# Transformer layer with cross-attention, tree-path causal attention and product-key top-k experts

A Trainium2 kernel in raw Bass, and a series of changes to it. Each change is traced through the code, then its result is given.

The kernel handles 4096 tokens as NT = 32 tiles of 128 rows. For each tile the attention steps compute a cross-attention and a causal attention over tree-path features, and the experts steps pick the top ten product-key experts per head and add their output. `run` overlaps the two halves: the attention of tile t is interleaved with the experts of tile t - 1, in an order fixed per engine by strings such as `DVE_ORDER`, with the first attention ahead of the loop and the last experts behind it. Every buffer (`x`, `c0`, `cT`, `x3`, `y`, the halves of `psA` and `psF`) has a single copy that is reused from tile to tile. Only explicit semaphores order the engines and the DMAs, with wait counts computed from the tile number.

## The inputs

The reference program's inputs, by name, type and shape:

~~~text
x: float32 [64, 64, 128]
ctx_768: float32 [64, 128, 96]
L0_xattn_Wq: float32 [128, 1024]
L0_xattn_Wk: float32 [96, 1024]
L0_xattn_Wv: float32 [96, 1024]
L0_xattn_Wo: float32 [1024, 128]
L0_xattn_bo: float32 [128]
L0_attn_Wp: float32 [128, 80]
L0_attn_bp: float32 [80]
L0_attn_Wv: float32 [128, 128]
L0_attn_Wo: float32 [128, 128]
L0_ffn_Wq: float32 [128, 256]
L0_ffn_bq: float32 [256]
L0_ffn_K1: float32 [32, 16]
L0_ffn_K2: float32 [32, 16]
L0_ffn_W_up: float32 [8192, 128]
L0_ffn_W_down: float32 [8192, 128]
~~~

## The kernel

This version passes the check below.

~~~python
from contextlib import ExitStack
import numpy as np
import concourse.bass as bass
from concourse import mybir
B, N, D = 64, 64, 128
M, CD = 128, 96
XH, XD = 16, 64
AH, DEPTH, AD = 16, 5, 8
NF = 2 ** DEPTH
FH, NSQ, TOPK, DQH = 8, 32, 10, 16
NE = NSQ * NSQ
PAIR = 2 * N
NT = B * N // PAIR
XHP = XH // 2
EC = NE // 128
NQ = 2 * FH
DROPPED = -3.0e38
FLOOR = -30000.0
CAND = [(TOPK + 1) // (i + 1) for i in range(TOPK + 1)]
NCAND = sum(CAND)
def build(nc, a):
    f32, f16 = mybir.dt.float32, mybir.dt.float16
    ALU, ACT, AX = mybir.AluOpType, mybir.ActivationFunctionType, mybir.AxisListType
    ctx = ExitStack()
    with ctx:
        def sb(name, shape, dt=f32):
            return ctx.enter_context(nc.sbuf_tensor(name, shape, dt))
        def sem(name):
            return ctx.enter_context(nc.semaphore(name))
        ident = sb("ident", [128, 128])
        ident16 = sb("ident16", [128, 128], f16)
        sel = sb("sel", [128, NE], f16)
        cmask = sb("cmask", [128, N])
        rootc = sb("rootc", [128, 1])
        ones = sb("ones", [1, 128])
        halfneg = sb("halfneg", [128, 1])
        wqT = sb("wqT", [128, XHP, D])
        wkT = sb("wkT", [128, XHP, CD])
        wvT = sb("wvT", [128, XHP, CD])
        wo = sb("wo", [128, XHP, D])
        bo = sb("bo", [1, D])
        wp = sb("wp", [D, AH * DEPTH])
        bp = sb("bp", [1, AH * DEPTH])
        awv = sb("awv", [D, D])
        awo = sb("awo", [D, D])
        fwqT = sb("fwqT", [128, 2, D])
        fbqT = sb("fbqT", [128, 2])
        keys = sb("keys", [128, 4, 2 * NSQ])
        wdT = sb("wdT", [D, NE])
        wup = sb("wup", [128, EC, D])
        qk = sb("qk", [D, XH, CD])
        vo = sb("vo", [CD, XH, D])
        fqk = sb("fqk", [D, FH * 2 * NSQ])
        fbk = sb("fbk", [1, FH * 2 * NSQ])
        x = sb("x", [128, D])
        c0 = sb("c0", [M, 2, CD])
        cT = sb("cT", [CD, 2, M])
        st = sb("st", [128, 6])
        mv = sb("mv", [128, 2])
        rstd = sb("rstd", [128, 1])
        xn = sb("xn", [128, D])
        xnT = sb("xnT", [D, 128])
        tT = sb("tT", [CD, 2, XH, N])
        negmax = sb("negmax", [128, 2, XHP])
        rowsum = sb("rowsum", [128, 2, XHP])
        rrow = sb("rrow", [128, 2, XHP])
        p = sb("p", [128, 2, XHP, M])
        pT = sb("pT", [M, 2, XH * N])
        uT = sb("uT", [CD, XH, 2, N])
        x2 = sb("x2", [128, D])
        st2 = sb("st2", [128, 6])
        mv2 = sb("mv2", [128, 2])
        rstd2 = sb("rstd2", [128, 1])
        xn2 = sb("xn2", [128, D])
        xn2T = sb("xn2T", [D, 128])
        alpha = sb("alpha", [128, AH, DEPTH])
        feat = sb("feat", [128, AH, NF])
        featT = sb("featT", [128, 4, 128])
        vblk = sb("vblk", [128, AH, 2, AD + 1])
        ap_ = sb("ap_", [128, 4, 4, N])
        am = sb("am", [128, 4, 4, N])
        arz = sb("arz", [N, AH, 2])
        actx = sb("actx", [N, 2, AH * AD])
        actxT = sb("actxT", [D, 128])
        x3 = sb("x3", [128, D])
        st3 = sb("st3", [128, 6])
        mv3 = sb("mv3", [128, 2])
        rstd3 = sb("rstd3", [128, 1])
        xn3 = sb("xn3", [128, D])
        xn3T = sb("xn3T", [D, 128])
        top = sb("top", [128, NQ, 16])
        tops = sb("tops", [128, NQ, 16])
        u = sb("u", [128, NQ, NSQ])
        u2 = sb("u2", [128, NQ, NSQ])
        us = sb("us", [128, FH, 2, 2 * NSQ], f16)
        usT = sb("usT", [128, FH, 128], f16)
        cand = sb("cand", [128, FH, NCAND])
        cand2 = sb("cand2", [128, FH, NCAND])
        best = sb("best", [128, FH, 16])
        cut = sb("cut", [128, FH])
        ebest = sb("ebest", [128, FH, TOPK])
        z = sb("z", [128, FH])
        rz = sb("rz", [128, FH])
        gh = sb("gh", [128, NE])
        ew = sb("ew", [128, 2, NE])
        mw = sb("mw", [128, 2, NE])
        wsum = sb("wsum", [128, NE])
        g = sb("g", [128, NE])
        gT = sb("gT", [128, EC, 128])
        y = sb("y", [128, D])
        psA = ctx.enter_context(nc.psum_tensor("psA", [128, 4, 512], f32))
        psF = ctx.enter_context(nc.psum_tensor("psF", [128, 4, 512], f32))
        a0 = psA[:, 0:2, :].rearrange("p a b -> p (a b)")
        a1 = psA[:, 2:4, :].rearrange("p a b -> p (a b)")
        f0 = psF[:, 0:2, :].rearrange("p a b -> p (a b)")
        f1 = psF[:, 2:4, :].rearrange("p a b -> p (a b)")
        aslot = [a0, a1]
        fslot = [f0, f1]
        names = """wload cload consts setup_ps setup_sb
            x_in c_in out_done
            dve_x dve_f pool_x var1 rstd1 xn_ready xnT_ps xnT_sb tT_ps tT0_sb tT1_sb
            sc_ps max_done exp_done rrow_done norm_done pT_ps pT_sb u_ps u0_sb u1_sb xo_ps x2_ready
            var2 rstd2_s xn2_ready xn2T_ps xn2T_sb pv_ps alpha_done v_sb feat_ready featT_ps featT_sb
            sim_ps sime am_done actx_ps actx_ready actxT_ps actxT_sb ao_ps var3 rstd3_s xn3_ready
            xn3T_ps xn3T_sb key_ps h_ps us_ready usT_ps usT_sb gelu_done best_ready ebest_done
            s_ps ew_done mw_done wsum_ready g_ready gT_ps gT_sb y_ps y_ready""".split()
        s = {n: sem(n) for n in names}
        loads = ctx.enter_context(nc.semaphore("loads"))
        block = ctx.enter_context(nc.Block())
        WEIGHTS = [(ident, a["ident"]), (ident16, a["ident16"]), (sel, a["sel"]), (cmask, a["cmask"]),
                   (rootc, a["rootc"]),
                   (wqT, a["wqT"].rearrange("(c p) d -> p c d", p=128)),
                   (wkT, a["wkT"].rearrange("(c p) d -> p c d", p=128)),
                   (wvT, a["wvT"].rearrange("(c p) d -> p c d", p=128)),
                   (wo, a["wo"].rearrange("(c p) d -> p c d", p=128)),
                   (bo, a["bo"]), (wp, a["wp"]), (bp, a["bp"]), (awv, a["awv"]), (awo, a["awo"]),
                   (fwqT, a["fwqT"].rearrange("(c p) d -> p c d", p=128)),
                   (fbqT, a["fbqT"]), (keys, a["keys"]), (wdT, a["wdT"]),
                   (wup, a["wup"].rearrange("(c p) d -> p c d", p=128))]
        xt = a["x"].rearrange("(t p) d -> t p d", p=128)
        ct = a["c"].rearrange("(t b) m c -> t m b c", b=2)
        ctT = a["cT"].rearrange("(t b) c m -> t c b m", b=2)
        yt = a["y"].rearrange("(t p) d -> t p d", p=128)
        def alternate(attention, experts, order):
            ia, ie = iter(attention), iter(experts)
            for k in order:
                yield next(ia) if k == "a" else next(ie)
        def run(eng, attention, experts, order, begin):
            assert order.count("a") == len(attention) and order.count("e") == len(experts)
            begin(0, None)
            for step in attention:
                step(0)
            def turn(t):
                begin(t, t - 1)
                for k, step in zip(order, alternate(attention, experts, order)):
                    step(t if k == "a" else t - 1)
            turn(1)
            with eng.Fori(2, NT) as t:
                turn(t)
            begin(None, NT - 1)
            for step in experts:
                step(NT - 1)
        def wait_past(eng, sm, count):
            if not (isinstance(count, int) and count <= 0):
                eng.wait_ge(sm, count)
        @block.sync
        def _(sp):
            for dst, src in WEIGHTS:
                sp.dma_start(dst[:], src).then_inc(s["wload"], 16)
            def load(t):
                sp.dma_start(x[:], xt[t]).then_inc(s["x_in"], 16)
                sp.dma_start(c0[:], ct[t]).then_inc(s["c_in"], 16)
                sp.dma_start(cT[:], ctT[t]).then_inc(s["c_in"], 16)
            load(0)
            with sp.Fori(1, NT) as t:
                sp.wait_ge(s["x2_ready"], t)
                sp.nop(nofuse=True)
                sp.wait_ge(s["u_ps"], 2 * t)
                sp.nop(nofuse=True)
                load(t)
                sp.wait_ge(s["y_ready"], t)
                sp.nop(nofuse=True)
                sp.dma_start(yt[t - 1], y[:]).then_inc(s["out_done"], 16)
            sp.wait_ge(s["y_ready"], NT)
            sp.dma_start(yt[NT - 1], y[:]).then_inc(s["out_done"], 16)
            sp.wait_ge(s["out_done"], 16 * NT)
        @block.tensor
        def _(pe):
            pe.wait_ge(s["wload"], 16 * len(WEIGHTS))
            pe.wait_ge(s["consts"], 1)
            def setup_round(n, mms):
                if n >= 1:
                    pe.wait_ge(s["setup_sb"], n)
                for out, lhsT, rhs in mms:
                    mm = pe.matmul(out, lhsT, rhs, start=True, stop=True)
                mm.then_inc(s["setup_ps"], 1)
            for j in range(4):
                mms = []
                for i in range(4):
                    h = 4 * j + i
                    r = 64 * (h % 2)
                    mms.append((psA[:, h % 2 + 2 * (j % 2), (i // 2) * CD:(i // 2 + 1) * CD],
                                wqT[r:r + 64, h // 2, :], wkT[r:r + 64, h // 2, :]))
                setup_round(j, mms)
            for j in range(4):
                mms = []
                for i in range(4):
                    h = 4 * j + i
                    r = 64 * (h % 2)
                    mms.append((psA[0:CD, h % 2 + 2 * (j % 2), (i // 2) * D:(i // 2 + 1) * D],
                                wvT[r:r + 64, h // 2, :], wo[r:r + 64, h // 2, :]))
                setup_round(4 + j, mms)
            kflat = keys[:].rearrange("p g i -> p (g i)")
            setup_round(8, [(f0[:, 256 * c:256 * c + 256], fwqT[:, c, :], kflat) for c in range(2)])
            setup_round(9, [(f1[0:1, 256 * c:256 * c + 256], fbqT[:, c:c + 1], kflat) for c in range(2)])
            pe.wait_ge(s["setup_sb"], 10)
            def xn_turn(t):
                pe.wait_ge(s["xn_ready"], t + 1)
                wait_past(pe, s["xn3_ready"], t)
                pe.transpose(a0[:, 0:128], xn[:], ident[:]).then_inc(s["xnT_ps"], 1)
            def queries(half):
                def step(t):
                    pe.wait_ge(s["xnT_sb"], t + 1)
                    wait_past(pe, s["actxT_sb"], t)
                    for i in range(8):
                        mm = pe.matmul(aslot[1 - half][0:CD, i * 128:i * 128 + 128], qk[:, 8 * half + i, :],
                                       xnT[:], start=True, stop=True)
                    mm.then_inc(s["tT_ps"], 1)
                return step
            def scores(b):
                def step(t):
                    pe.wait_ge(s["tT0_sb"], t + 1)
                    pe.wait_ge(s["tT1_sb"], t + 1)
                    pe.wait_ge(s["c_in"], 32 * (t + 1))
                    for k in range(XHP):
                        mm = pe.matmul(aslot[1 - b][:, k * M:k * M + M],
                                       tT[:, b, 2 * k:2 * k + 2, :].rearrange("c h q -> c (h q)"),
                                       cT[:, b, :], start=True, stop=True)
                    mm.then_inc(s["sc_ps"], 1)
                return step
            def probs_turn(b):
                def step(t):
                    pe.wait_ge(s["norm_done"], 2 * t + 1 + b)
                    for k in range(XHP):
                        mm = pe.transpose(aslot[1 - b][:, k * 128:k * 128 + 128], p[:, b, k, :], ident[:])
                    mm.then_inc(s["pT_ps"], 1)
                return step
            def mix(b):
                def step(t):
                    pe.wait_ge(s["pT_sb"], 2 * t + 1 + b)
                    for j in range(2):
                        mm = pe.matmul(aslot[1 - b][0:CD, j * 512:j * 512 + 512], c0[:, b, :],
                                       pT[:, b, j * 512:j * 512 + 512], start=True, stop=True)
                    mm.then_inc(s["u_ps"], 1)
                return step
            def cross_out(t):
                pe.wait_ge(s["u0_sb"], t + 1)
                pe.wait_ge(s["u1_sb"], t + 1)
                pe.matmul(a1[:, 0:D], ones[:], bo[:], start=True, stop=False)
                for h in range(XH):
                    mm = pe.matmul(a1[:, 0:D], uT[:, h, :, :].rearrange("c b q -> c (b q)"), vo[:, h, :],
                                   start=False, stop=(h == XH - 1))
                mm.then_inc(s["xo_ps"], 1)
            def xn2_turn(t):
                pe.wait_ge(s["xn2_ready"], t + 1)
                pe.transpose(a0[:, 0:128], xn2[:], ident[:]).then_inc(s["xn2T_ps"], 1)
            def paths_values(t):
                pe.wait_ge(s["xn2T_sb"], t + 1)
                pe.matmul(a1[:, 0:AH * DEPTH], ones[:], bp[:], start=True, stop=False)
                pe.matmul(a1[:, 0:AH * DEPTH], xn2T[:], wp[:], start=False, stop=True)
                pe.matmul(a1[:, 128:256], xn2T[:], awv[:], start=True, stop=True).then_inc(s["pv_ps"], 1)
            def feat_turn(t):
                pe.wait_ge(s["feat_ready"], t + 1)
                ff = feat[:].rearrange("p (c r) f -> p c (r f)", c=4)
                for c in range(4):
                    mm = pe.transpose(a0[:, c * 128:c * 128 + 128], ff[:, c, :], ident[:])
                mm.then_inc(s["featT_ps"], 1)
            def similarity(t):
                pe.wait_ge(s["featT_sb"], t + 1)
                pe.wait_ge(s["alpha_done"], t + 1)
                pe.wait_ge(s["v_sb"], 2 * (t + 1))
                for c in range(4):
                    for b in range(2):
                        for r in range(4):
                            ft = featT[32 * r:32 * r + 32, c, N * b:N * b + N]
                            mm = pe.matmul(psA[N * b:N * b + N, r, c * N:c * N + N], ft, ft,
                                           start=True, stop=True, tile_position=(32 * r, N * b))
                mm.then_inc(s["sim_ps"], 1)
            def tree_mix(t):
                pe.wait_ge(s["am_done"], t + 1)
                for h in range(AH):
                    mm = pe.matmul(a0[0:N, h * 18:h * 18 + 18], am[:, h % 4, h // 4, :],
                                   vblk[:, h, :, :].rearrange("p b d -> p (b d)"), start=True, stop=True)
                mm.then_inc(s["actx_ps"], 1)
            def tree_turn(t):
                pe.wait_ge(s["actx_ready"], t + 1)
                pe.nop(nofuse=True)
                for b in range(2):
                    mm = pe.transpose(a1[:, b * N:b * N + N], actx[:, b, :], ident[0:N, 0:N])
                mm.then_inc(s["actxT_ps"], 1)
            def tree_out(t):
                pe.wait_ge(s["actxT_sb"], t + 1)
                pe.matmul(a0[:, 0:D], actxT[:], awo[:], start=True, stop=True).then_inc(s["ao_ps"], 1)
            def xn3_turn(t):
                pe.wait_ge(s["xn3_ready"], t + 1)
                wait_past(pe, s["gT_sb"], t)
                pe.transpose(f0[:, 0:128], xn3[:], ident[:]).then_inc(s["xn3T_ps"], 1)
            def key_scores(t):
                pe.wait_ge(s["xn3T_sb"], t + 1)
                wait_past(pe, s["y_ready"], t)
                pe.matmul(f1[:, 0:512], ones[:], fbk[:], start=True, stop=False)
                pe.matmul(f1[:, 0:512], xn3T[:], fqk[:], start=False, stop=True).then_inc(s["key_ps"], 1)
            def hidden(t):
                for j in range(2):
                    mm = pe.matmul(f0[:, j * 512:j * 512 + 512], xn3T[:], wdT[:, j * 512:j * 512 + 512],
                                   start=True, stop=True)
                mm.then_inc(s["h_ps"], 1)
            f1h = psF[:, 2, :].bitcast(f16)
            def keys_turn(t):
                pe.wait_ge(s["us_ready"], t + 1)
                for h in range(FH):
                    mm = pe.transpose(f1h[:, h * 128:h * 128 + 128], us[:, h, :, :].rearrange("p a b -> p (a b)"),
                                      ident16[:])
                mm.then_inc(s["usT_ps"], 1)
            def sums(h):
                def step(t):
                    if h == 0:
                        pe.wait_ge(s["usT_sb"], t + 1)
                        pe.wait_ge(s["gelu_done"], t + 1)
                    elif h >= 2:
                        pe.wait_ge(s["mw_done"], FH * t + h - 1)
                    for j in range(2):
                        mm = pe.matmul(fslot[h % 2][:, j * 512:j * 512 + 512], usT[:, h, :],
                                       sel[:, j * 512:j * 512 + 512], start=True, stop=True)
                    mm.then_inc(s["s_ps"], 1)
                return step
            def g_turn(t):
                pe.wait_ge(s["g_ready"], t + 1)
                for c in range(EC):
                    mm = pe.transpose(f0[:, c * 128:c * 128 + 128], g[:, c * 128:c * 128 + 128], ident[:])
                mm.then_inc(s["gT_ps"], 1)
            def experts_out(t):
                pe.wait_ge(s["gT_sb"], t + 1)
                for c in range(EC):
                    mm = pe.matmul(f1[:, 0:D], gT[:, c, :], wup[:, c, :], start=(c == 0), stop=(c == EC - 1))
                mm.then_inc(s["y_ps"], 1)
            attention = [xn_turn, queries(0), queries(1), scores(0), scores(1), probs_turn(0), probs_turn(1),
                         mix(0), mix(1), cross_out, xn2_turn, paths_values, feat_turn, similarity, tree_mix,
                         tree_turn, tree_out]
            experts = [xn3_turn, key_scores, hidden, keys_turn] + [sums(h) for h in range(FH)] + [g_turn, experts_out]
            run(pe, attention, experts, PE_ORDER, lambda ta, te: None)
        @block.scalar
        def _(act):
            for j in range(4):
                act.wait_ge(s["setup_ps"], j + 1)
                act.activation(qk[:, 4 * j:4 * j + 4, :].rearrange("p (i e) c -> p e i c", e=2),
                               psA[:, 2 * (j % 2):2 * (j % 2) + 2, 0:2 * CD].rearrange("p e (i c) -> p e i c", i=2),
                               ACT.Copy, scale=float(XD) ** -0.5).then_inc(s["setup_sb"], 1)
            for j in range(4):
                act.wait_ge(s["setup_ps"], j + 5)
                act.activation(vo[:, 4 * j:4 * j + 4, :].rearrange("p (i e) c -> p e i c", e=2),
                               psA[0:CD, 2 * (j % 2):2 * (j % 2) + 2, 0:2 * D].rearrange("p e (i c) -> p e i c", i=2),
                               ACT.Copy).then_inc(s["setup_sb"], 1)
            act.wait_ge(s["setup_ps"], 9)
            act.activation(fqk[:], f0[:, 0:512], ACT.Copy).then_inc(s["setup_sb"], 1)
            act.wait_ge(s["setup_ps"], 10)
            act.activation(fbk[:], f1[0:1, 0:512], ACT.Copy).then_inc(s["setup_sb"], 1)
            def copy_step(waits, out, in_, signal, scale=None):
                def step(t):
                    for name, per, k in waits:
                        act.wait_ge(s[name], t * per + k)
                    if scale is None:
                        act.activation(out, in_, ACT.Copy).then_inc(s[signal], 1)
                    else:
                        act.activation(out, in_, ACT.Identity, scale=scale, bias=0.0).then_inc(s[signal], 1)
                return step
            take_xnT = copy_step([("xnT_ps", 1, 1)], xnT[:], a0[:, 0:128], "xnT_sb")
            take_tT = copy_step([("tT_ps", 2, 1)], tT[:, :, 0:8, :].rearrange("c b h q -> c h b q"),
                                a1[0:CD, :].rearrange("c (h b q) -> c h b q", h=8, b=2), "tT0_sb")
            def exps(b):
                def step(t):
                    act.wait_ge(s["max_done"], 2 * t + 1 + b)
                    for k in range(XHP):
                        ins = act.activation(p[:, b, k, :], aslot[1 - b][:, k * M:k * M + M], ACT.Exp,
                                             bias=negmax[:, b, k:k + 1], accum_out=rowsum[:, b, k:k + 1])
                    ins.then_inc(s["exp_done"], 1)
                return step
            def take_pT(b):
                return copy_step([("pT_ps", 2, 1 + b)], pT[:, b, :], aslot[1 - b][:, :], "pT_sb")
            def take_u(b):
                return copy_step([("u_ps", 2, 1 + b)], uT[:, :, b, :],
                                 aslot[1 - b][0:CD, :].rearrange("c (h q) -> c h q", h=XH), f"u{b}_sb")
            take_xn2T = copy_step([("xn2T_ps", 1, 1)], xn2T[:], a0[:, 0:128], "xn2T_sb")
            def alphas(t):
                act.wait_ge(s["pv_ps"], t + 1)
                act.activation(alpha[:].rearrange("p h d -> p (h d)"), a1[:, 0:AH * DEPTH], ACT.Tanh,
                               scale=0.5).then_inc(s["alpha_done"], 1)
                for b in range(2):
                    act.activation(vblk[N * b:N * b + N, :, b, 0:AD],
                                   a1[N * b:N * b + N, 128:256].rearrange("p (h d) -> p h d", h=AH),
                                   ACT.Copy).then_inc(s["v_sb"], 1)
            take_featT = copy_step([("featT_ps", 1, 1)], featT[:].rearrange("p c t -> p (c t)"), a0[:, 0:512],
                                   "featT_sb", scale=rootc[:, 0:1])
            def tree_exp(t):
                act.wait_ge(s["sim_ps"], t + 1)
                act.activation(ap_[:].rearrange("p r c q -> p r (c q)"), psA[:, :, 0:256], ACT.Exp)\
                   .then_inc(s["sime"], 1)
            take_actxT = copy_step([("actxT_ps", 1, 1)], actxT[:], a1[:, 0:128], "actxT_sb")
            take_xn3T = copy_step([("xn3T_ps", 1, 1)], xn3T[:], f0[:, 0:128], "xn3T_sb")
            def gelu(t):
                act.wait_ge(s["h_ps"], t + 1)
                act.activation(gh[:], f0[:, :], ACT.Gelu).then_inc(s["gelu_done"], 1)
            take_usT = copy_step([("usT_ps", 1, 1)], usT[:].rearrange("p h t -> p (h t)"),
                                 psF[:, 2, :].bitcast(f16), "usT_sb")
            def exp_best(t):
                act.wait_ge(s["best_ready"], t + 1)
                act.activation(ebest[:], best[:, :, 0:TOPK], ACT.Exp).then_inc(s["ebest_done"], 1)
            def exp_sums(h):
                def step(t):
                    act.wait_ge(s["s_ps"], FH * t + h + 1)
                    wait_past(act, s["mw_done"], FH * t + max(h - 1, 0))
                    act.activation(ew[:, h % 2, :], fslot[h % 2][:, :], ACT.Exp).then_inc(s["ew_done"], 1)
                return step
            take_gT = copy_step([("gT_ps", 1, 1)], gT[:].rearrange("p c t -> p (c t)"), f0[:, :], "gT_sb")
            attention = [take_xnT, take_tT, exps(0), exps(1), take_pT(0), take_pT(1), take_u(0), take_u(1),
                         take_xn2T, alphas, take_featT, tree_exp, take_actxT]
            experts = [take_xn3T, gelu, take_usT, exp_best] + [exp_sums(h) for h in range(FH)] + [take_gT]
            run(act, attention, experts, ACT_ORDER, lambda ta, te: None)
        @block.vector
        def _(dve):
            dve.memset(ones[:], 1.0).then_inc(s["consts"], 1)
            class Links:
                def __init__(self, sm, per_tile):
                    self.sm, self.per_tile = sm, per_tile
                def begin(self, t):
                    if t is not None:
                        self.base, self.n = t * self.per_tile, 0
                def done(self, ins):
                    ins.then_inc(self.sm, 1)
                    self.n += 1
                def wait(self):
                    dve.wait_ge(self.sm, self.base + self.n)
                def wait_apart(self):
                    self.wait()
                    dve.nop(nofuse=True)
                def end(self):
                    assert self.n == self.per_tile, self.n
            la = Links(s["dve_x"], DVE_A)
            le = Links(s["dve_f"], DVE_E)
            def norm_steps(src, st_, mv_, rs_, out, name_v, name_r, name_o):
                def stats(t):
                    la.done(dve.bn_stats(st_[:], src))
                    la.wait_apart()
                    la.done(dve.bn_aggr(mv_[:], st_[:]))
                    la.wait()
                    dve.tensor_scalar_add(mv_[:, 1:2], mv_[:, 1:2], 1e-5).then_inc(s[name_v], 1)
                def apply(t):
                    dve.wait_ge(s[name_r], t + 1)
                    dve.tensor_scalar(out[:], src, mv_[:, 0:1], rs_[:, 0:1], ALU.subtract, ALU.mult)\
                       .then_inc(s[name_o], 1)
                return stats, apply
            n1 = norm_steps(x[:], st, mv, rstd, xn, "var1", "rstd1", "xn_ready")
            n2 = norm_steps(x2[:], st2, mv2, rstd2, xn2, "var2", "rstd2_s", "xn2_ready")
            n3 = norm_steps(x3[:], st3, mv3, rstd3, xn3, "var3", "rstd3_s", "xn3_ready")
            def norm1(t):
                dve.wait_ge(s["x_in"], 16 * (t + 1))
                n1[0](t)
                n1[1](t)
            def take_tT(t):
                dve.wait_ge(s["tT_ps"], 2 * t + 2)
                dve.tensor_copy(tT[:, :, 8:16, :].rearrange("c b h q -> c h b q"),
                                a0[0:CD, :].rearrange("c (h b q) -> c h b q", h=8, b=2)).then_inc(s["tT1_sb"], 1)
            def maxes(b):
                def step(t):
                    dve.wait_ge(s["sc_ps"], 2 * t + 1 + b)
                    dve.tensor_reduce(negmax[:, b, :], aslot[1 - b][:, :].rearrange("p (k m) -> p k m", k=XHP),
                                      AX.X, ALU.max, negate=True).then_inc(s["max_done"], 1)
                return step
            def rrows(b):
                def step(t):
                    dve.wait_ge(s["exp_done"], 2 * t + 1 + b)
                    dve.reciprocal(rrow[:, b, :], rowsum[:, b, :]).then_inc(s["rrow_done"], 1)
                return step
            def add_cross(t):
                dve.wait_ge(s["xo_ps"], t + 1)
                dve.tensor_tensor(x2[:], x[:], a1[:, 0:D], ALU.add).then_inc(s["x2_ready"], 1)
                dve.wait_ge(s["x2_ready"], t + 1)
                n2[0](t)
                n2[1](t)
            def tree_norm(t):
                dve.wait_ge(s["actx_ps"], t + 1)
                m = a0[0:N, 0:AH * 18].rearrange("q (h b d) -> q h b d", h=AH, b=2)
                la.done(dve.reciprocal(arz[:], m[:, :, :, AD]))
                la.wait()
                for b in range(2):
                    ins = dve.tensor_tensor(actx[:, b, :].rearrange("q (h d) -> q h d", h=AH), m[:, :, b, 0:AD],
                                            arz[:, :, b].unsqueeze(2).to_broadcast([N, AH, AD]), ALU.mult)
                ins.then_inc(s["actx_ready"], 1)
            def add_tree(t):
                wait_past(dve, s["y_ready"], t)
                dve.wait_ge(s["ao_ps"], t + 1)
                la.done(dve.tensor_tensor(x3[:], x2[:], a0[:, 0:D], ALU.add))
                la.wait()
                n3[0](t)
                n3[1](t)
            f1k = f1[:, 0:512].rearrange("p (k i) -> p k i", k=NQ)
            def key_tops(t):
                dve.wait_ge(s["key_ps"], t + 1)
                dve.nop(nofuse=True)
                for k in range(NQ):
                    ins = dve.max(top[:, k, 0:8], f1k[:, k, :])
                le.done(ins)
                le.wait()
                le.done(dve.tensor_tensor(u[:], f1k, top[:, :, 0:1].to_broadcast([128, NQ, NSQ]), ALU.subtract))
                le.wait()
                le.done(dve.tensor_scalar_max(u[:], u[:], FLOOR))
                le.wait_apart()
                for k in range(NQ):
                    ins = dve.max(tops[:, k, 0:8], u[:, k, :])
                uh = u[:].rearrange("p (h e) i -> p h (e i)", h=FH)
                le.done(dve.tensor_copy(us[:, :, 0, :], uh))
                le.wait()
                dve.tensor_tensor(us[:, :, 1, :], uh, us[:, :, 0, :], ALU.subtract).then_inc(s["us_ready"], 1)
            def key_tops2(t):
                le.wait_apart()
                for k in range(NQ):
                    ins = dve.match_replace(u2[:, k, :], tops[:, k, 0:8], u[:, k, :], DROPPED)
                le.done(ins)
                le.wait_apart()
                for k in range(NQ):
                    ins = dve.max(tops[:, k, 8:16], u2[:, k, :])
                le.done(ins)
            def candidates(t):
                le.wait()
                tv = tops[:].rearrange("p (h e) r -> p h e r", e=2)
                at, i = 0, 0
                while i <= TOPK:
                    w = CAND[i]
                    n = CAND.count(w)
                    shape = [128, FH, n, w]
                    dst = cand[:, :, at:at + n * w].rearrange("p h (n w) -> p h n w", n=n)
                    le.done(dve.tensor_tensor(dst, tv[:, :, 0, i:i + n].unsqueeze(3).to_broadcast(shape),
                                              tv[:, :, 1, 0:w].unsqueeze(2).to_broadcast(shape), ALU.add))
                    at += n * w
                    i += n
                le.wait_apart()
                for h in range(FH):
                    ins = dve.max(best[:, h, 0:8], cand[:, h, :])
                le.done(ins)
                le.wait_apart()
                for h in range(FH):
                    ins = dve.match_replace(cand2[:, h, :], best[:, h, 0:8], cand[:, h, :], DROPPED)
                le.done(ins)
                le.wait_apart()
                for h in range(FH):
                    ins = dve.max(best[:, h, 8:16], cand2[:, h, :])
                ins.then_inc(s["best_ready"], 1)
                dve.wait_ge(s["best_ready"], t + 1)
                le.done(dve.tensor_tensor(cut[:], best[:, :, TOPK - 1], best[:, :, TOPK], ALU.add))
                le.wait()
                le.done(dve.tensor_scalar_mul(cut[:], cut[:], 0.5))
                dve.wait_ge(s["ebest_done"], t + 1)
                le.done(dve.reduce_sum(z[:], ebest[:], AX.X))
                le.wait()
                le.done(dve.reciprocal(rz[:], z[:]))
                le.wait()
            def mask_sum(h):
                def step(t):
                    dve.wait_ge(s["ew_done"], FH * t + h + 1)
                    dve.scalar_tensor_tensor(out=mw[:, h % 2, :], in0=fslot[h % 2][:, :], scalar=cut[:, h:h + 1],
                                             in1=ew[:, h % 2, :], op0=ALU.is_ge, op1=ALU.mult)\
                       .then_inc(s["mw_done"], 1)
                    dve.wait_ge(s["mw_done"], FH * t + h + 1)
                    if h == 0:
                        wait_past(dve, s["g_ready"], t)
                        ins = dve.tensor_scalar_mul(wsum[:], mw[:, 0, :], rz[:, 0:1])
                    else:
                        ins = dve.scalar_tensor_tensor(out=wsum[:], in0=mw[:, h % 2, :], scalar=rz[:, h:h + 1],
                                                       in1=wsum[:], op0=ALU.mult, op1=ALU.add)
                    if h < FH - 1:
                        le.done(ins)
                        le.wait()
                    else:
                        ins.then_inc(s["wsum_ready"], 1)
                return step
            def add_experts(t):
                dve.wait_ge(s["y_ps"], t + 1)
                wait_past(dve, s["out_done"], 16 * t)
                dve.tensor_tensor(y[:], x3[:], f1[:, 0:D], ALU.add).then_inc(s["y_ready"], 1)
            attention = [norm1, take_tT, maxes(0), maxes(1), rrows(0), rrows(1), add_cross, tree_norm, add_tree]
            experts = [key_tops, key_tops2, candidates] + [mask_sum(h) for h in range(FH)] + [add_experts]
            def begin(ta, te):
                la.begin(ta)
                le.begin(te)
            run(dve, attention, experts, DVE_ORDER, begin)
            le.end()
            la.end()
        @block.gpsimd
        def _(pool):
            pool.memset(halfneg[:], -0.5).then_inc(s["pool_x"], 1)
            pool.memset(feat[:, :, 0:1], 1.0).then_inc(s["pool_x"], 1)
            pool.memset(vblk[:], 0.0).then_inc(s["pool_x"], 1)
            pool.wait_ge(s["pool_x"], 3)
            for b in range(2):
                pool.memset(vblk[N * b:N * b + N, :, b, AD:AD + 1], 1.0).then_inc(s["pool_x"], 1)
            pool.wait_ge(s["pool_x"], 5)
            pool.wait_ge(s["wload"], 16 * len(WEIGHTS))
            def root(name_v, mv_, rs_, name_r):
                def step(t):
                    pool.wait_ge(s[name_v], t + 1)
                    pool.tensor_tensor(rs_[:], mv_[:, 1:2], halfneg[:], ALU.pow).then_inc(s[name_r], 1)
                return step
            def norm(b):
                def step(t):
                    pool.wait_ge(s["rrow_done"], 2 * t + 1 + b)
                    pool.tensor_tensor(p[:, b, :, :], p[:, b, :, :],
                                       rrow[:, b, :].unsqueeze(2).to_broadcast([128, XHP, M]), ALU.mult)\
                        .then_inc(s["norm_done"], 1)
                return step
            def features(t):
                pool.wait_ge(s["alpha_done"], t + 1)
                for l in range(DEPTH):
                    w = 2 ** l
                    ins = pool.tensor_tensor(feat[:, :, w:2 * w], feat[:, :, 0:w],
                                             alpha[:, :, l:l + 1].to_broadcast([128, AH, w]), ALU.mult)
                    if l < DEPTH - 1:
                        ins.then_inc(s["pool_x"], 1)
                        pool.wait_ge(s["pool_x"], 5 + (DEPTH - 1) * t + l + 1)
                ins.then_inc(s["feat_ready"], 1)
            def causal(t):
                pool.wait_ge(s["sime"], t + 1)
                pool.wait_ge(s["v_sb"], 2 * t + 2)
                pool.tensor_tensor(am[:].rearrange("p r c q -> p (r c) q"), ap_[:].rearrange("p r c q -> p (r c) q"),
                                   cmask[:].unsqueeze(1).to_broadcast([128, AH, N]), ALU.mult)\
                    .then_inc(s["am_done"], 1)
            def gate(t):
                pool.wait_ge(s["wsum_ready"], t + 1)
                pool.wait_ge(s["gelu_done"], t + 1)
                pool.tensor_tensor(g[:], wsum[:], gh[:], ALU.mult).then_inc(s["g_ready"], 1)
            attention = [root("var1", mv, rstd, "rstd1"), norm(0), norm(1), root("var2", mv2, rstd2, "rstd2_s"),
                         features, causal, root("var3", mv3, rstd3, "rstd3_s")]
            run(pool, attention, [gate], POOL_ORDER, lambda ta, te: None)
DVE_A = 8
DVE_E = 24
PE_ORDER = "e" "a" "e" "a" "e" "a" "a" "a" "e" "a" "e" "a" "e" "a" "e" "a" "e" "a" "e" "a" "e" "a" "e" "a" "e" "a" "a" "a" "e" "e" "a"
ACT_ORDER = "e" "a" "a" "e" "a" "a" "e" "e" "e" "a" "e" "a" "e" "a" "e" "a" "e" "a" "e" "a" "e" "a" "e" "a" "a" "e"
DVE_ORDER = "a" "e" "a" "a" "a" "e" "a" "a" "e" "eeeee" "a" "eee" "a" "e" "a"
POOL_ORDER = "aaaaaaea"[0:8]
def kernel(**inputs):
    import concourse.bacc as bacc
    from concourse.bass_utils import run_bass_kernel_spmd
    w = {k: np.asarray(v) for k, v in inputs.items()}
    cc = np.ascontiguousarray
    keys = np.zeros((128, 4, 2 * NSQ), np.float32)
    for i in range(4):
        keys[32 * i:32 * i + DQH, i, 0:NSQ] = w["L0_ffn_K1"].T
        keys[32 * i + DQH:32 * i + 2 * DQH, i, NSQ:] = w["L0_ffn_K2"].T
    pair = np.arange(NE)
    one = np.concatenate([np.arange(NSQ)[:, None] == pair // NSQ, np.arange(NSQ)[:, None] == pair % NSQ])
    last = np.array([0] + [f.bit_length() for f in range(1, NF)])
    weight = np.array([sum(2.0 ** -d for d in range(max(l, 1), DEPTH + 1)) for l in last]) / DEPTH
    arrays = {
        "x": cc(w["x"].reshape(B * N, D)), "c": cc(w["ctx_768"]), "cT": cc(w["ctx_768"].transpose(0, 2, 1)),
        "ident": np.eye(128, dtype=np.float32), "ident16": np.eye(128, dtype=np.float16),
        "sel": np.concatenate([one, one]).astype(np.float16),
        "cmask": (np.arange(N)[None, :] >= (np.arange(128) % N)[:, None]).astype(np.float32),
        "rootc": np.tile(np.sqrt(weight), 4).astype(np.float32)[:, None],
        "wqT": cc(w["L0_xattn_Wq"].T), "wkT": cc(w["L0_xattn_Wk"].T), "wvT": cc(w["L0_xattn_Wv"].T),
        "wo": cc(w["L0_xattn_Wo"]), "bo": w["L0_xattn_bo"][None, :],
        "wp": w["L0_attn_Wp"], "bp": w["L0_attn_bp"][None, :], "awv": w["L0_attn_Wv"], "awo": w["L0_attn_Wo"],
        "fwqT": cc(w["L0_ffn_Wq"].T), "fbqT": cc(w["L0_ffn_bq"].reshape(2, 128).T), "keys": keys,
        "wdT": cc(w["L0_ffn_W_down"][0:NE].T), "wup": cc(w["L0_ffn_W_up"][0:NE]),
    }
    nc = bacc.Bacc("TRN2", target_bir_lowering=False, num_devices=1)
    aps = {k: nc.dram_tensor(k + "_dram", v.shape, mybir.dt.from_np(v.dtype), kind="ExternalInput").ap()
           for k, v in arrays.items()}
    aps["y"] = nc.dram_tensor("y_dram", (B * N, D), mybir.dt.float32, kind="ExternalOutput").ap()
    build(nc, aps)
    r = run_bass_kernel_spmd(nc, [{k + "_dram": v for k, v in arrays.items()}], core_ids=[0])
    return r.results[0]["y_dram"].reshape(B, N, D)
~~~

## The check

Each version is built for the chip and then run in the instruction-level simulator with its race detector on. The run must end, and the outputs must be finite and agree with the reference within bounds. A version can fail by a data race (a PSUM bank conflict among them), a semaphore race, a deadlock, NaN or inf, wrong values, a read of memory that it has not written, or a refusal by the build. The simulator fills memory that was never written with NaN and refuses most reads of bytes that still belong to an earlier tile.

## Change 1, to the kernel above

~~~diff
--- before.py
+++ after.py
@@ -150,13 +150,10 @@
             begin(0, None)
             for step in attention:
                 step(0)
-            def turn(t):
+            with eng.Fori(1, NT) as t:
                 begin(t, t - 1)
                 for k, step in zip(order, alternate(attention, experts, order)):
                     step(t if k == "a" else t - 1)
-            turn(1)
-            with eng.Fori(2, NT) as t:
-                turn(t)
             begin(None, NT - 1)
             for step in experts:
                 step(NT - 1)
@@ -497,7 +494,6 @@
                                             arz[:, :, b].unsqueeze(2).to_broadcast([N, AH, AD]), ALU.mult)
                 ins.then_inc(s["actx_ready"], 1)
             def add_tree(t):
-                wait_past(dve, s["y_ready"], t)
                 dve.wait_ge(s["ao_ps"], t + 1)
                 la.done(dve.tensor_tensor(x3[:], x2[:], a0[:, 0:D], ALU.add))
                 la.wait()
~~~

The change folds the separate `turn(1)` into one loop, `eng.Fori(1, NT)`, inside `run`, and removes the `y_ready` wait from `add_tree`. Two things are to be checked: whether every wait count built from `t - 1` is right on the loop's first trip, and whether `add_tree` writes `x3` only after `add_experts` of the previous tile has finished reading it.

`wait_past` skips a count only when it is a Python integer of zero or less; a loop register always yields `eng.wait_ge(sm, count)`. On the trip t = 1 the experts run with 0: `key_scores` waits for `y_ready` >= 0, `exp_sums(0)` and `exp_sums(1)` for `mw_done` >= 0, `add_experts` for `out_done` >= 0, all met by a fresh semaphore. `xn3_turn` needs `xn3_ready` >= 1, which `add_tree(0)` ahead of the loop supplies, and `le.begin` sets its base to 0 * 24. These counts are right.

`DVE_ORDER` ends in `tree_norm(t)`, `add_experts(t - 1)`, `add_tree(t)`. `add_experts` reads `x3` and signals only `y_ready`. `add_tree` writes `x3` behind `dve.wait_ge(s["ao_ps"], t + 1)`, which reaches back through `tree_out`, `actxT_sb`, `tree_turn` and `actx_ready` to `tree_norm(t)`, the step in front of that read.

The Trainium skill's page "VectorE: DVE Perf Modes" calls the flush between two Vector ops a start-to-start gap and not a data fence, so queue position alone does not prove that read finished. At t = 1 the write of `x3` races with the read in `add_experts(0)`.

Verdict: it fails with a data race.

Result: the version failed with a data race.

~~~text
RaceCondition: Single-core race (core 0)
WRITE(x3) without proper synchronization with prior op READ(x3) which is DVE instruction #158, but this WRITE is only synchronized with DVE instructions through #157.
Prior Instruction I-1174 : DVE TensorTensor wait:S[out_done]>=R[DVE_tmp_1171] out=[dt.float32@y_set:[[128, 128], [1, 128]]] in=[dt.float32@x3_set:[[128, 128], [1, 128]], dt.float32@psF_set+1024:[[2048, 128], [1, 128]]] op=AluOpType.add  update:S[y_ready]++1
Current Instruction I-1176 : DVE TensorTensor wait:S[ao_ps]>=R[DVE_tmp_889] out=[dt.float32@x3_set:[[128, 128], [1, 128]]] in=[dt.float32@x2_set:[[128, 128], [1, 128]], dt.float32@psA_set:[[2048, 128], [1, 128]]] op=AluOpType.add  update:S[dve_x]++1
~~~

## Change 2, to the kernel above

~~~diff
--- before.py
+++ after.py
@@ -150,13 +150,10 @@
             begin(0, None)
             for step in attention:
                 step(0)
-            def turn(t):
+            with eng.Fori(1, NT) as t:
                 begin(t, t - 1)
                 for k, step in zip(order, alternate(attention, experts, order)):
                     step(t if k == "a" else t - 1)
-            turn(1)
-            with eng.Fori(2, NT) as t:
-                turn(t)
             begin(None, NT - 1)
             for step in experts:
                 step(NT - 1)
@@ -174,12 +171,9 @@
             load(0)
             with sp.Fori(1, NT) as t:
                 sp.wait_ge(s["x2_ready"], t)
-                sp.nop(nofuse=True)
                 sp.wait_ge(s["u_ps"], 2 * t)
-                sp.nop(nofuse=True)
                 load(t)
                 sp.wait_ge(s["y_ready"], t)
-                sp.nop(nofuse=True)
                 sp.dma_start(yt[t - 1], y[:]).then_inc(s["out_done"], 16)
             sp.wait_ge(s["y_ready"], NT)
             sp.dma_start(yt[NT - 1], y[:]).then_inc(s["out_done"], 16)
~~~

The change folds `turn(1)` into a single `eng.Fori(1, NT)` loop in `run` and removes the three `nop` instructions after the waits in the sync engine's loop. Two things are to be checked: whether the `x2_ready`, `u_ps` and `y_ready` waits each still hold back the DMAs that follow them, and whether the experts' wait counts are right when `t - 1` is zero.

`load(t)` still stands behind `sp.wait_ge(s["x2_ready"], t)` and `sp.wait_ge(s["u_ps"], 2 * t)`, and the store of `yt[t - 1]` behind `sp.wait_ge(s["y_ready"], t)`. A DMA's semaphore wait is carried out on the issuing sequencer before dispatch, and the removed `nop` instructions raised no semaphore. `x2_ready` = t means `add_cross(t - 1)` has read `x`; `u_ps` = 2t means both `mix` steps of tile t - 1 have read `c0`, after the `scores` that read `cT`; `y_ready` = t means `add_experts(t - 1)` has written `y`. All three waits hold back their DMAs.

With t = 1 the experts get 0 from a register, so `wait_past` emits waits where the integer form emitted none. `key_scores` asks `y_ready` >= 0, `xn3_turn` asks `gT_sb` >= 0, `mask_sum(0)` asks `g_ready` >= 0, `exp_sums(0)` and `exp_sums(1)` ask `mw_done` >= 0 and `add_experts` asks `out_done` >= 0; zero passes each. The others start at one, as in `ew_done` >= 8 * 0 + h + 1, and `le.base` is 0 * 24. The loop makes 31 trips, so with one tail each tile gets its experts once.

Verdict: it passes the check.

Result: the version passed the check.

## Change 3, on top of change 2

This one passes the check and is taken as given; a later change starts from it.

~~~diff
--- before.py
+++ after.py
@@ -171,9 +171,12 @@
             load(0)
             with sp.Fori(1, NT) as t:
                 sp.wait_ge(s["x2_ready"], t)
+                sp.nop(nofuse=True)
                 sp.wait_ge(s["u_ps"], 2 * t)
+                sp.nop(nofuse=True)
                 load(t)
                 sp.wait_ge(s["y_ready"], t)
+                sp.nop(nofuse=True)
                 sp.dma_start(yt[t - 1], y[:]).then_inc(s["out_done"], 16)
             sp.wait_ge(s["y_ready"], NT)
             sp.dma_start(yt[NT - 1], y[:]).then_inc(s["out_done"], 16)
~~~

## Change 4, on top of change 3

~~~diff
--- before.py
+++ after.py
@@ -171,7 +171,6 @@
             load(0)
             with sp.Fori(1, NT) as t:
                 sp.wait_ge(s["x2_ready"], t)
-                sp.nop(nofuse=True)
                 sp.wait_ge(s["u_ps"], 2 * t)
                 sp.nop(nofuse=True)
                 load(t)
@@ -494,7 +493,6 @@
                                             arz[:, :, b].unsqueeze(2).to_broadcast([N, AH, AD]), ALU.mult)
                 ins.then_inc(s["actx_ready"], 1)
             def add_tree(t):
-                wait_past(dve, s["y_ready"], t)
                 dve.wait_ge(s["ao_ps"], t + 1)
                 la.done(dve.tensor_tensor(x3[:], x2[:], a0[:, 0:D], ALU.add))
                 la.wait()
~~~

The change removes the `nop` between the `x2_ready` and `u_ps` waits in the sync engine's loop and the `y_ready` wait at the head of `add_tree`. Two things are to be checked: whether the `x2_ready` wait still holds back the load of `x`, and whether `add_experts` of the previous tile has finished reading `x3` when `add_tree` writes it.

`sp.wait_ge(s["x2_ready"], t)` remains the first instruction of the sync loop, followed by `sp.wait_ge(s["u_ps"], 2 * t)`, a `nop` and `load(t)`. The waits are taken by the sequencer that issues the DMAs, and the removed `nop` raised no semaphore. `x2_ready` reaches t when `add_cross(t - 1)` has read `x`, so the load of `x` stays held back.

`x3` has one copy. `add_experts(t - 1)` reads it in `dve.tensor_tensor(y[:], x3[:], f1[:, 0:D], ALU.add)` and signals `y_ready`. The next step in `DVE_ORDER` is `add_tree(t)`, whose first op writes `x3` and now waits only for `ao_ps` >= t + 1. `ao_ps` comes from `tree_out(t)`, which needs `actxT_sb`, then `actxT_ps`, then `actx_ready` from `tree_norm(t)`; that step stands in front of `add_experts(t - 1)`.

The chain thus proves Vector work complete up to `tree_norm(t)` and not the read after it. Adjacent places in the Vector queue fix the issue order only. On the first trip, t = 1, `add_tree(1)` writes `x3` unordered against the read in `add_experts(0)`: a data race.

Verdict: it fails with a data race.

Result: the version failed with a data race.

~~~text
RaceCondition: Single-core race (core 0)
WRITE(x3) without proper synchronization with prior op READ(x3) which is DVE instruction #158, but this WRITE is only synchronized with DVE instructions through #157.
Prior Instruction I-1173 : DVE TensorTensor wait:S[out_done]>=R[DVE_tmp_1170] out=[dt.float32@y_set:[[128, 128], [1, 128]]] in=[dt.float32@x3_set:[[128, 128], [1, 128]], dt.float32@psF_set+1024:[[2048, 128], [1, 128]]] op=AluOpType.add  update:S[y_ready]++1
Current Instruction I-1175 : DVE TensorTensor wait:S[ao_ps]>=R[DVE_tmp_888] out=[dt.float32@x3_set:[[128, 128], [1, 128]]] in=[dt.float32@x2_set:[[128, 128], [1, 128]], dt.float32@psA_set:[[2048, 128], [1, 128]]] op=AluOpType.add  update:S[dve_x]++1
~~~

## Change 5, on top of change 2

~~~diff
--- before.py
+++ after.py
@@ -491,7 +491,6 @@
                                             arz[:, :, b].unsqueeze(2).to_broadcast([N, AH, AD]), ALU.mult)
                 ins.then_inc(s["actx_ready"], 1)
             def add_tree(t):
-                wait_past(dve, s["y_ready"], t)
                 dve.wait_ge(s["ao_ps"], t + 1)
                 la.done(dve.tensor_tensor(x3[:], x2[:], a0[:, 0:D], ALU.add))
                 la.wait()
~~~

The change removes the wait on `y_ready` at the head of `add_tree`, which then begins with its wait on `ao_ps`. Two things are to be checked: whether the write of `x3` in `add_tree` is ordered after the read of `x3` in `add_experts` of the previous tile, and whether `xn3` is rewritten only after `xn3_turn` has read the previous tile's values.

`add_experts(t - 1)` and `add_tree(t)` are the last two steps of a turn in `DVE_ORDER`. The first reads `x3` into `y` and increments `y_ready`; the second writes `x3` from `x2` and `a0[:, 0:D]`. The one wait left ahead of that write, `ao_ps` >= t + 1, is signalled by `tree_out(t)`. PE has issued `experts_out(t - 1)` before `tree_out(t)`, but that gives `y_ps`, which lets `add_experts` start and says nothing of its end. `tree_out` itself needs `actxT_sb`, which leads back to `actx_ready` of `tree_norm(t)`, one step ahead of `add_experts`. No count on the path includes the read, and VectorE issue order is not completion. At t = 1 the write of `x3` races with the read in `add_experts(0)`.

`xn3` is written at the end of `add_tree(t)` and read by `xn3_turn(t - 1)`, the first PE step of the same turn. `tree_out(t)` is the last, and matmuls, a PE transpose among them, complete in program order, so `ao_ps` covers that read. `xn3` is safe; the fault is in `x3`.

Verdict: it fails with a data race.

Result: the version failed with a data race.

~~~text
RaceCondition: Single-core race (core 0)
WRITE(x3) without proper synchronization with prior op READ(x3) which is DVE instruction #158, but this WRITE is only synchronized with DVE instructions through #157.
Prior Instruction I-1171 : DVE TensorTensor wait:S[out_done]>=R[DVE_tmp_1168] out=[dt.float32@y_set:[[128, 128], [1, 128]]] in=[dt.float32@x3_set:[[128, 128], [1, 128]], dt.float32@psF_set+1024:[[2048, 128], [1, 128]]] op=AluOpType.add  update:S[y_ready]++1
Current Instruction I-1173 : DVE TensorTensor wait:S[ao_ps]>=R[DVE_tmp_886] out=[dt.float32@x3_set:[[128, 128], [1, 128]]] in=[dt.float32@x2_set:[[128, 128], [1, 128]], dt.float32@psA_set:[[2048, 128], [1, 128]]] op=AluOpType.add  update:S[dve_x]++1
~~~
